# A change to a kernel

A Trainium2 kernel in raw Bass. Each change is traced through the code before it is run; then its result is given, and at the end why.

## The inputs

From the reference program:

~~~python
kernel_name = 'mk_early_fusion_d1_tok_img1024_r4_d3165b'
~~~

The reference program's inputs, by name, type and shape:

~~~text
x: float32 [8, 512, 256, 4]
txt: float32 [8, 128, 256]
L0_tok_weight: float32 [256, 4]
L0_tok_weighted_sum: float32 [256, 256]
L0_attn_W_Q: float32 [16, 64, 256]
L0_attn_b_Q: float32 [16, 64]
L0_attn_W_K: float32 [16, 64, 256]
L0_attn_b_K: float32 [16, 64]
L0_attn_W_V: float32 [16, 64, 256]
L0_attn_b_V: float32 [16, 64]
L0_attn_W_O: float32 [16, 256, 64]
L0_attn_b_O: float32 [256]
L0_ffn_w_gate: float32 [768, 256]
L0_ffn_w_up: float32 [768, 256]
L0_ffn_w_down: float32 [256, 768]
~~~

## The kernel

This version passes the check below. Parts that the changes do not touch are left out, as marked.

~~~python
import concourse.bass as bass
from concourse import mybir
from contextlib import ExitStack
F32, F16, I16, U16 = mybir.dt.float32, mybir.dt.float16, mybir.dt.int16, mybir.dt.uint16
I32, U32 = mybir.dt.int32, mybir.dt.uint32
ALU = mybir.AluOpType
ACT = mybir.ActivationFunctionType
AX = mybir.AxisListType
RMAX = bass.bass_isa.ReduceOp.max
B = 8
T_IMG, T_TXT = 512, 128
T = T_IMG + T_TXT
TT = T // 128
HT = T // 2
D = 256
KT = D // 128
DC = 4
HEADS, DH = 16, 64
HD = HEADS * DH
PAIRS = HEADS // 2
F = 768
FT = F // 128
BLK = 32
NBLK = FT * D // BLK
LN_EPS = 1e-5
QMAX16, QMAX4 = 32767.0, 7.0
W_SCALE = 8.0
M_UNIT = 32768.0
RING = 4
LEAD = 4
UNITS = B * FT
GC = 1024
NG = FT * B * T // GC
DT = 4
ND = B * TT // DT
class Ready:
    def __init__(self, eng, sem, base=0):
        self.eng, self.sem, self.base, self.n = eng, sem, base, 0
    def __call__(self, ins, wait=True):
        self.n += 1
        ins.then_inc(self.sem, 1)
        if wait:
            self.eng.wait_ge(self.sem, self.base + self.n)
def build(nc, xT, txt, ws, wb, wq, wk, wv, wo, bq, bk, bv, bo, w_up, w_gate, w_down, out):
    ctx = ExitStack()
    with ctx:
        sem = lambda name: ctx.enter_context(nc.semaphore(name))
# ... lines 48 to 50 left out
        def place(name, shape, dt, where=None):
            where = at if where is None else where
            n = mybir.dt.size(dt)
            for k in shape[1:]:
                n *= k
            t = nc.alloc_sbuf_tensor_at(name, shape, dt, offset=where[0])
            where[0] += -(-n // 32) * 32
            assert where[0] <= end, (name, where[0])
            return t
        ident = place("ident", [128, 128], F32)
# ... lines 61 to 88 left out
        XB = 2 * KT * T
        x_at = at[0]
        X = place("X", [128, B * XB], F16)
# ... lines 92 to 119 left out
        probs = place("probs", [128, RING, 2, HT], F32, a)
        psum_p = place("psum_p", [128, 2, T], F32, a)
        assert a[0] <= h_at
        o_raw = [place(f"o_raw{i}", [128, T], F32, a) for i in range(2)]
        sums = place("sums", [128, HT], F32, a)
        inv = place("inv", [128, HT], F32, a)
        o_norm = place("o_norm", [128, T], F32, a)
        o_hi = place("o_hi", [128, PAIRS, T], F16, a)
        o_lo = place("o_lo", [128, PAIRS, T], F16, a)
        h2 = place("h2", [128, TT, D], F32, a)
        xn2 = place("xn2", [128, TT, D], F32, a)
        a = [stage_at]
        G = place("G", [128, FT, B * T], F32, a)
# ... lines 133 to 151 left out
        ps = ctx.enter_context(nc.psum_tensor("ps", [128, 8, 512], F32))
        work = [ps[:, 0:2, :], ps[:, 2:4, :]]
# ... lines 154 to 156 left out
        h_dram = nc.dram_tensor("h_scratch", [B, TT, 128, D], F32, kind="Internal").ap()
        u_dram = nc.dram_tensor("u_scratch", [128, FT * B * T], F32, kind="Internal").ap()
        S_SCORE, S_OUT, S_X, S_XI, S_U, S_UM, S_G, S_GM, S_T, S_TM, S_O, S_OM, S_Y, S_TMP, S_RED, S_ALL = (
# ... lines 160 to 172 left out
        work_full = [sem("work0_full"), sem("work1_full")]
        work_free = [sem("work0_free"), sem("work1_free")]
        score_ready, prob_ready, av_done, av_saved = sem("score_ready"), sem("prob_ready"), sem("av_done"), sem("av_saved")
        sum_done, q_hi_ready, k_hi_ready = sem("sum_done"), sem("q_hi_ready"), sem("k_hi_ready")
        prep_chain, qk_ready, nmax_ready, row_chain = sem("prep_chain"), sem("qk_ready"), sem("nmax_ready"), sem("row_chain")
        unit_ready, v_staged = sem("unit_ready"), sem("v_staged")
        v_projected, v_copied = sem("v_projected"), sem("v_copied")
        inverted, o_hi_ready, o_lo_ready = sem("inverted"), sem("o_hi_ready"), sem("o_lo_ready")
        h_loaded, h2_stored, xn2_ready, x2_max = sem("h_loaded"), sem("h2_stored"), sem("xn2_ready"), sem("x2_max")
        red_ready, red_done, scales_ready, scale_chain = sem("red_ready"), sem("red_done"), sem("scales_ready"), sem("scale_chain")
        xh_ready, xl_ready, xq_chain = sem("xh_ready"), sem("xl_ready"), sem("xq_chain")
        unit_done, unit_copied, g_max, u_max, u_stored = sem("unit_done"), sem("unit_copied"), sem("g_max"), sem("u_max"), [sem(f"u_stored{i}") for i in range(3)]
        sq_start = sem("sq_start")
        gq_ready, sg_ready, sq_ready, p_ready, p_max = sem("gq_ready"), sem("sg_ready"), sem("sq_ready"), sem("p_ready"), sem("p_max")
# ... lines 187 to 191 left out
        def n_prob(S, u, h):
            return 20 * (S + 1) + 2 * u + h + 1
        def n_av(S, u):
            return 10 * (S + 1) + u + 1
        def n_sum(S, u, h=1):
            half, j = divmod(u, TT)
            return 16 * (S + 1) + half * 8 + (max(j, 1) - 1) * 2 + h + 1
        def back(S, u, n):
            return (S, u - n) if u >= n else (S - 1, u - n + 10)
        START = [("Q", 0, 0), ("K", 0, 1)] + [("max", k, (1 + k) % 2) for k in range(10)] + [("row", 0, 1), ("Q", 1, 0)]
        TAIL = [("inv", 0, 1), ("sum", 0, 0), ("inv", 1, 0), ("O", 0, 1), ("O", 1, 0), ("O", 2, 1), ("O", 3, 0), ("O", 4, 1),
                ("L", 0, 0), ("L", 1, 1), ("L", 2, 0), ("L", 3, 1), ("L", 4, 0)]
        def counted(order, x, upto=None):
            n = 0
            for name, k, y in order:
                n += x == y
                if (name, k) == upto:
                    break
            return n
        def finishing(s):
            return min(s, 2) if isinstance(s, int) else 2
        def slot_base(x, b, s, last=False):
            per_slot = 8 if x == 0 else 7
            short = (3 if x == 0 else 0)
            per_batch = 8 * per_slot - short + counted(TAIL, x)
            skipped = (0 if s < 7 else (1 - x if s == 7 else 7)) if last else 0
            before = (0, 6)[s] if x == 0 and isinstance(s, int) and s < 2 else per_slot * s - short
            return counted(START, x) + per_batch * b + before - skipped
        def n_work(b, s, use, i=0, last=False):
            x0, x1 = slot_base(0, b, s, last), slot_base(1, b, s, last)
            if use == "sum":
                return 0, x0 + 1
            if use == "inv":
                return 0, x0 + 2
            if use == "max":
                return (0, x0 + finishing(s) + (i + 1) // 2) if i % 2 else (1, x1 + i // 2 + 2)
            if use == "row":
                return 1, x1 + 7
            if use == "Q":
                return 0, x0 + finishing(s) + 6
            return 1, x1 + 1
        def n_tail(b, last, use, i):
            x = {(name, k): y for name, k, y in TAIL}[use, i]
            return x, slot_base(x, b, 8, last) + counted(TAIL, x, (use, i))
        def n_start(use, i=0):
            x = {(name, k): y for name, k, y in START}[use, i]
            return x, counted(START, x, (use, i))
        TAIL_AFTER_SUM = counted(TAIL, 0) - counted(TAIL, 0, ("sum", 0))
        def slots(body, b, last):
            eng = body.eng
            body(b, 0, 0, False)
            body(b, 1, 1, False)
            with eng.Fori(0, 2) as g:
                body(b, 2 + 2 * g, 0, False)
                body(b, 3 + 2 * g, 1, False)
            body(b, 6, 0, last)
            body(b, 7, 1, last)
        block = ctx.enter_context(nc.Block())
        @block.sync
        def _(sp):
            sp.dma_start(ws_sb[:, :, :], ws.rearrange("(k p) o -> p k o", p=128)).then_inc(ws_loaded, 16)
            sp.dma_start(wb_sb[:, :, :], wb.rearrange("d o -> (d o)").unsqueeze(0).to_broadcast([128, DC * D]).rearrange("p (d o) -> p d o", d=DC)
                         ).then_inc(wb_loaded, 16)
            for i in range(4):
                sp.dma_start(xbuf[i][:, :, :, :], xT[0, i]).then_inc(x_loaded[i], 16)
            with sp.Fori(1, B) as b:
                for i in range(4):
                    sp.wait_ge(tok_done, 4 * (b - 1) + i + 1)
                    sp.dma_start(xbuf[i][:, :, :, :], xT[bass.ds(b, 1), i].rearrange("a p k d t -> (a p) k d t")
                                 ).then_inc(x_loaded[i], 16)
            sp.wait_ge(h_stored, 16 * B)
            sp.wait_ge(work_full[0], 1)
            with sp.Fori(0, B) as b:
                sp.wait_ge(h2_stored, 16 * b)
                sp.dma_start(h2[:, :, :], h_dram[bass.ds(b, 1)].rearrange("a j p d -> p (a j) d")).then_inc(h_loaded, 16)
                sp.wait_ge(xn2_ready, TT * (b + 1))
                sp.dma_start(h_dram[bass.ds(b, 1)].rearrange("a j p d -> p (a j) d"), h2[:, :, :]).then_inc(h2_stored, 16)
            with sp.Fori(0, B) as b:
                for f in range(FT):
                    sp.wait_ge(unit_copied, 3 + UNITS + FT * b + f + 1)
                    sp.dma_start(u_dram[:, bass.ds(b * T + f * B * T, T)], ubuf[f % 3][:, :]
                                 ).then_inc(u_stored[f % 3], 16)
            for k in range(3):
                sp.wait_ge(u_stored[k], 16 * 2 * B)
            sp.wait_ge(unit_done, 2 * UNITS)
            for k in range(2):
                sp.dma_start(uin[k][:, :], u_dram[:, k * GC:(k + 1) * GC]).then_inc(u_loaded[k], 16)
            with sp.Fori(1, NG // 2) as c:
                for k in range(2):
                    sp.wait_ge(uq_ready, 2 * (c - 1) + k + 1)
                    sp.dma_start(uin[k][:, :], u_dram[:, bass.ds(c * 2 * GC + k * GC, GC)]).then_inc(u_loaded[k], 16)
            hd = h_dram.rearrange("b j p d -> (b j) p d")
            sp.wait_ge(scales_ready, 3)
            sp.wait_ge(h2_stored, 16 * B)
            with sp.Fori(0, ND // 2) as c:
# ... lines 287 to 291 left out
        def _(pool):
# ... lines 293 to 311 left out
            def pool_slot(b, s, par, last):
                S = 8 * b + s
# ... lines 314 to 334 left out
            def all_max(k):
                width = 2 if k == 2 else 1
                pool.wait_ge(red_ready, k + 1)
                pool.partition_all_reduce(sc[:, 18 + 2 * k:18 + 2 * k + width], sc[:, 30:30 + width], 128, RMAX).then_inc(red_done, 1)
# ... lines 339 to 350 left out
        def _(pe):
            mm = nc.tensor.matmul
            def tok(b, i):
                pe.wait_ge(x_loaded[i], 16 * (b + 1))
                pe.wait_ge(h_copied, 4 * b + i + 1)
                for n in range(KT * DC):
                    k, d = divmod(n, DC)
                    last = mm(ps[:, i, 0:D], xbuf[i][:, k, d, :], w2[:, k, d, :], start=n == 0, stop=n == KT * DC - 1)
                last.then_inc(tok_done, 1)
            def xn_transposes(b):
                for i in range(TT):
                    pe.wait_ge(xn_ready, TT * b + i + 1)
                    pe.wait_ge(x_lo_ready, TT * b + (1 if i == 4 else 0))
                    for k in range(KT):
                        last = nc.tensor.transpose(ps[:, 4 + i % 4, k * 128:(k + 1) * 128], xn[:, i, k * 128:(k + 1) * 128], ident[:, :])
                    last.then_inc(xt_done, 1)
# ... lines 367 to 396 left out
            def use(where, fill):
                x, n = where
                pe.wait_ge(work_free[x], n - 1)
                fill(work[x]).then_inc(work_full[x], 1)
            def project(wi, bb, pair):
                def fill(w):
                    n = 0
                    for k in range(KT):
                        for wt, xs in ((w_hi[wi], (0, 1)), (w_lo[wi], (0,))):
                            lhsT = wt[:, k, bass.ds(pair * 128, 128)]
                            for xp in xs:
                                for half in range(2):
                                    last = mm(w[:, half, 0:HT], lhsT, X[:, bass.ds(bb * XB + (xp * KT + k) * T + half * HT, HT)],
                                              start=n < 2, stop=n >= 10)
                                    n += 1
                    return last
                return fill
            def project_v(bb, j):
                if j > 1:
                    pe.wait_ge(v_copied, TT * bb + j - 1)
                n = 0
                for k in range(KT):
                    for xp, wt in ((0, w_hi[2]), (0, w_lo[2]), (1, w_hi[2])):
                        lhsT = X[:, bass.ds(bb * XB + (xp * KT + k) * T + j * 128, 128)]
                        for c in range(2):
                            last = mm(v_bank[j % 2][:, c, :], lhsT, wt[:, k, c * 512:(c + 1) * 512], start=n < 2, stop=n >= 10)
                            n += 1
                last.then_inc(v_projected, 1)
            def max_tile(par, i):
                def fill(w):
                    t, h = divmod(i, 2)
                    for half in range(2):
                        last = mm(w[:, half, 0:HT], qA[par][:, h, t * 128:(t + 1) * 128], kA[par][:, h, half * HT:(half + 1) * HT],
                                  start=True, stop=True)
                    return last
                return fill
            def max_row(w):
                flat = w.rearrange("p a n -> p (a n)")
                for h in range(2):
                    for t in range(TT):
                        last = mm(flat[64 + 32 * h:65 + 32 * h, t * 128:(t + 1) * 128], nmax16[:, 2 * t + h:2 * t + h + 1], ident16[:, :],
                                  start=True, stop=True)
                return last
            def sum_rows(w):
                for i in range(4):
                    h, half = divmod(i, 2)
                    last = mm(w[32 * i:32 * i + 32, 0, 0:HT], ones[:, :], psum_p[:, h, half * HT:(half + 1) * HT], start=True, stop=True)
                return last
            def spread_inv(w):
                for half in range(2):
                    for h in range(2):
                        row = 32 * (2 * h + half)
                        last = mm(w[64 * h:64 * h + 64, half, 0:HT], ident[:, row:row + 1].to_broadcast([128, DH]), inv[:, :], start=True, stop=True)
                return last
            def out_tile(j):
                def fill(w):
                    n = 0
                    for p in range(PAIRS):
                        for ot, wt in ((o_hi, wo_hi), (o_hi, wo_lo), (o_lo, wo_hi)):
                            last = mm(w[:, 0, 0:D], ot[:, p, j * 128:(j + 1) * 128], wt[:, p, :], start=n == 0, stop=n == 3 * PAIRS - 1)
                            n += 1
                    return last
                return fill
            def xn2_tile(j):
                def fill(w):
                    for k in range(KT):
                        last = nc.tensor.transpose(w[:, 0, k * 128:(k + 1) * 128], xn2[:, j, k * 128:(k + 1) * 128], ident[:, :])
                    return last
                return fill
            def attend(S, par, u):
                half, j = divmod(u, TT)
                if u == 0:
                    pe.wait_ge(v_staged, S + 1)
                    pe.wait_ge(av_saved, S)
                pe.wait_ge(prob_ready, n_prob(S, u, 1))
                for h in range(2):
                    last = mm(av[64 * h:64 * h + 64, half, :], v_pair[par][:, j, 64 * h:64 * h + 64],
                              probs[:, (10 * par + u) % RING, h, :], start=j == 0, stop=j == TT - 1)
                last.then_inc(av_done, 1)
            def pe_slot(b, s, par, last):
                S = 8 * b + s
# ... lines 478 to 481 left out
                def maximum_of(i):
                    if nxt and 0 <= i < 10:
                        use(n_work(b, s, "max", i, last), max_tile(other, i))
                if finish:
                    pe.wait_ge(work_free[1], n_work(b, s - 1, "row", last=last)[1])
                else:
                    pe.wait_ge(v_copied, TT * (b + 1))
                for u in range(10):
                    half, j = divmod(u, TT)
                    for h in range(2):
                        pe.wait_ge(prob_ready, n_prob(*back(S, u, 1), h))
                        mm(score[h], kA[par][:, h, j * 128:(j + 1) * 128], qA[par][:, h, half * HT:(half + 1) * HT], start=True, stop=False)
                        mm(score[h], kB[par][0:65, h, j * 128:(j + 1) * 128], qB[par][0:65, h, half * HT:(half + 1) * HT],
                           start=False, stop=True).then_inc(score_ready, 1)
                    if u == 0 and nxt:
                        use(n_work(b, s, "K", last=last), project(1, b + (s + 1) // 8, (s + 1) % 8))
                    if u == 1 and finish:
                        pe.wait_ge(sum_done, 16 * (S + 1))
                        use(n_work(b, s, "sum", last=last), sum_rows)
                    if u == 2 and finishing(s) == 2:
                        pe.wait_ge(inverted, S - 1)
                        use(n_work(b, s, "inv", last=last), spread_inv)
                    if u == 3 and nxt:
                        pe.wait_ge(qk_ready, S + 2)
                    maximum_of(2 * (u - 3))
                    if u >= 2:
                        attend(S, par, u - 2)
                    elif finish:
# ... lines 510 to 514 left out
                if ahead:
                    use(n_work(b, s, "Q", last=last), project(0, b + (s + 2) // 8, (s + 2) % 8))
            pe_slot.eng = pe
            def pe_tail(b, last):
                attend(8 * b + 7, 1, 8)
                attend(8 * b + 7, 1, 9)
                pe.wait_ge(inverted, 8 * b + 7)
                use(n_tail(b, last, "inv", 0), spread_inv)
                if not last:
                    project_v(b + 1, 0)
                pe.wait_ge(sum_done, 16 * (8 * b + 9))
                use(n_tail(b, last, "sum", 0), sum_rows)
                if not last:
                    pe.wait_ge(av_saved, 8 * (b + 1))
                    project_v(b + 1, 1)
                pe.wait_ge(inverted, 8 * b + 8)
                use(n_tail(b, last, "inv", 1), spread_inv)
                if not last:
                    project_v(b + 1, 2)
                pe.wait_ge(o_lo_ready, 8 * (b + 1))
                for i in range(TT):
                    use(n_tail(b, last, "O", i), out_tile(i))
                if not last:
                    project_v(b + 1, 3)
                    project_v(b + 1, 4)
                for i in range(TT):
                    pe.wait_ge(xn2_ready, TT * b + i + 1)
                    use(n_tail(b, last, "L", i), xn2_tile(i))
# ... lines 543 to 598 left out
        def _(act):
# ... lines 600 to 613 left out
            def copy_h(b, tiles=range(4)):
                for i in tiles:
                    act.wait_ge(tok_done, 4 * b + i + 1)
                    fn(h_all[:, bass.ds(b * TT + i, 1), :].rearrange("p a d -> p (a d)"), ps[:, i, 0:D], ACT.Copy).then_inc(h_copied, 1)
            def split_x(b):
                for i in range(TT):
                    act.wait_ge(xt_done, TT * b + i + 1)
                    dst = X[:, bass.ds(b * XB, KT * T)].rearrange("p (k t) -> p k t", k=KT)[:, :, i * 128:(i + 1) * 128]
                    fn(dst, ps[:, 4 + i % 4, 0:D].rearrange("p (k t) -> p k t", k=KT), ACT.Copy).then_inc(x_hi_ready, 1)
# ... lines 623 to 649 left out
            act.sem_inc(prob_ready, 20)
            def hi_part(dst, wi, sem_hi, where, P, pair, par):
                x, n = where
                act.wait_ge(work_full[x], n)
                for h in range(2):
                    fn(dst[par][0:64, h, :].rearrange("p (a n) -> p a n", a=2), work[x][64 * h:64 * h + 64, :, 0:HT], ACT.Identity,
                       bias=b_scaled[64 * h:64 * h + 64, wi, bass.ds(pair, 1)]).then_inc(sem_hi, 1)
            def move_rows(where, par):
                x, n = where
                act.wait_ge(work_full[x], n)
                for h in range(2):
                    flat = work[x].rearrange("p a n -> p (a n)")
                    ins = fn(qB[par][64:65, h, :], flat[64 + 32 * h:65 + 32 * h, 0:T], ACT.Copy)
                    ins.then_inc(work_free[x] if h else row_chain, 1)
            def copy_v(bb, j):
                act.wait_ge(v_projected, TT * bb + j + 1)
                fn(v_all[:, j, :], v_bank[j % 2].rearrange("p a n -> p (a n)"), ACT.Copy).then_inc(v_copied, 1)
            def o_high(b, pair, where):
                x, n = where
                act.wait_ge(work_free[x], n)
                act.wait_ge(work_full[1], slot_base(1, b, 0) - 2)
                fn(o_hi[:, bass.ds(pair, 1), :].rearrange("p a t -> p (a t)"), o_norm[:, :], ACT.Identity,
                   bias=b_scaled[:, 2, bass.ds(pair, 1)]).then_inc(o_hi_ready, 1)
            def copy_sums(S, where):
                x, n = where
                act.wait_ge(inverted, S)
                act.wait_ge(work_full[x], n)
                fn(sums[:, :], work[x][:, 0, 0:HT], ACT.Copy).then_inc(work_free[x], 1)
            def save_output(S, par):
                act.wait_ge(av_done, n_av(S, 9))
                fn(o_raw[par][:, :].rearrange("p (a n) -> p a n", a=2), av, ACT.Copy).then_inc(av_saved, 1)
            def stage_v(S, pair, par):
                act.wait_ge(av_done, 10 * S)
                act.wait_ge(v_copied, TT * (S // 8 + 1))
                fn(v_pair[par][:, :, :], v_all[:, :, bass.ds(pair * 128, 128)], ACT.Copy).then_inc(v_staged, 1)
            def act_slot(b, s, par, last):
                S = 8 * b + s
# ... lines 687 to 690 left out
                for u in range(10):
# ... lines 692 to 697 left out
                        hi_part(kA, 1, k_hi_ready, n_work(b, s, "K", last=last), S + 1, (s + 1) % 8, other)
                    if u == 1 and finish:
                        copy_sums(S - 1, n_work(b, s, "sum", last=last))
                        save_output(S - 1, other)
                    if u == 5 and not (isinstance(s, int) and s == 7):
                        stage_v(S + 1, s + 1, other)
                    if u == 4 and finishing(s) == 2:
                        o_high(b, s - 2, n_work(b, s, "inv", last=last))
                    if u == 8 and nxt:
                        move_rows(n_work(b, s, "row", last=last), other)
                if ahead:
                    hi_part(qA, 0, q_hi_ready, n_work(b, s, "Q", last=last), S + 2, (s + 2) % 8, par)
            act_slot.eng = act
            def act_tail(b, last):
                save_output(8 * b + 7, 1)
                o_high(b, 6, n_tail(b, last, "inv", 0))
                if not last:
                    act.wait_ge(v_staged, 8 * (b + 1))
                    copy_v(b + 1, 0)
                copy_sums(8 * b + 7, n_tail(b, last, "sum", 0))
                if not last:
                    copy_v(b + 1, 1)
                o_high(b, 7, n_tail(b, last, "inv", 1))
                if not last:
                    for j in range(2, TT):
                        copy_v(b + 1, j)
                    stage_v(8 * (b + 1), 0, 0)
                for i in range(TT):
                    x, n = n_tail(b, last, "L", i)
                    act.wait_ge(work_full[x], n)
                    dst = X32[:, bass.ds(b * (XB // 2), KT * T)].rearrange("p (k t) -> p k t", k=KT)[:, :, i * 128:(i + 1) * 128]
                    fn(dst, work[x][:, 0, 0:D].rearrange("p (k t) -> p k t", k=KT), ACT.Copy).then_inc(work_free[x], 1)
            hi_part(qA, 0, q_hi_ready, n_start("Q", 0), 0, 0, 0)
            hi_part(kA, 1, k_hi_ready, n_start("K", 0), 0, 0, 0)
# ... lines 732 to 742 left out
            def copy_unit(n, f, dst):
                act.wait_ge(unit_done, n + 1)
                fn(dst.rearrange("p (a n) -> p a n", a=2), ps[:, 2 * (f % 3):2 * (f % 3) + 2, 0:HT], ACT.Copy).then_inc(unit_copied, 1)
# ... lines 746 to 779 left out
        def _(dve):
# ... lines 781 to 839 left out
            NORM = 2 + 3 + 4 + 3 + 3
# ... lines 841 to 864 left out
            def normalise(dst, src, ready):
                for j in range(TT):
                    v.tensor_scalar(dst[:, j, :], src(j), bn2[:, j, 0:1], rs[:, 0, j:j + 1], ALU.subtract, ALU.mult).then_inc(ready, 1)
            h_tile = lambda b, j: h_all[:, bass.ds(b * TT + j, 1), :].rearrange("p a d -> p (a d)")
            def stats1(b, between=lambda: None):
                dve.wait_ge(h_copied, 4 * (b + 2))
                dve.wait_ge(xn_ready, TT * b)
                for j in range(TT):
                    ins = v.bn_stats(bn6[:, j, :], h_tile(b, j))
                row_stats(b, ins, between)
            def normalise1(b):
                dve.wait_ge(xt_done, TT * b)
                normalise(xn, lambda j: h_tile(b, j), xn_ready)
            def low_x(b):
                part = lambda hl, j: X[:, bass.ds(b * XB + hl * KT * T, KT * T)].rearrange("p (k t) -> p k t", k=KT)[:, :, j * 128:(j + 1) * 128]
                for j in range(TT):
                    dve.wait_ge(x_hi_ready, TT * b + j + 1)
                    v.tensor_tensor(part(1, j), ps[:, 4 + j % 4, 0:D].rearrange("p (k t) -> p k t", k=KT), part(0, j), ALU.subtract).then_inc(x_lo_ready, 1)
# ... lines 883 to 896 left out
            def low_part(Pq, where, wi, par, pair):
                x, n = where
                hi, sem_hi = ((qA, q_hi_ready), (kA, k_hi_ready))[wi]
                dst, rows = ((qA, slice(64, 128)), (kB, slice(0, 64)))[wi]
                for h in range(2):
                    bias = b_second if h else b_scaled
                    dve.wait_ge(sem_hi, 2 * Pq + h + 1)
                    ins = v.scalar_tensor_tensor(dst[par][rows, h, :].rearrange("p (a n) -> p a n", a=2), work[x][64 * h:64 * h + 64, :, 0:HT],
                                                 bias[0:64, wi, bass.ds(pair, 1)],
                                                 hi[par][0:64, h, :].rearrange("p (a n) -> p a n", a=2), ALU.add, ALU.subtract)
                    ins.then_inc(work_free[x] if h else prep_chain, 1)
                if wi == 0:
                    v.tensor_copy(qB[par][0:64, :, :], qA[par][0:64, :, :]).then_inc(prep_chain, 1)
                else:
                    v.tensor_copy(kA[par][64:128, :, :], kA[par][0:64, :, :]).then_inc(qk_ready, 1)
            def low_parts(Pq, where_q, where_k, par, pair):
                low_part(Pq, where_q, 0, par, pair)
                low_part(Pq, where_k, 1, par, pair)
            def maximum(where, i):
                x, n = where
                dve.wait_ge(work_full[x], n)
                v.tensor_reduce(nmax[:, i:i + 1], work[x][:, :, 0:HT], op=ALU.max, axis=AX.XY, negate=True).then_inc(work_free[x], 1)
            def to_unit(last_where):
                x, n = last_where
                dve.wait_ge(work_free[x], n)
                v.tensor_scalar(nmax16[:, :], nmax[:, :], 1.0 / M_UNIT, None, ALU.mult).then_inc(nmax_ready, 1)
            def invert_sums(where):
                x, n = where
                dve.wait_ge(work_free[x], n)
                v.reciprocal(inv[:, :], sums[:, :]).then_inc(inverted, 1)
            def scale_output(b, pair, par, where):
                x, n = where
                dve.wait_ge(work_full[x], n)
                dve.wait_ge(av_saved, 8 * b + pair + 1)
                dve.wait_ge(o_lo_ready, 8 * b + pair)
                two = lambda t: t.rearrange("p (a n) -> p a n", a=2)
                v.tensor_tensor(two(o_norm[:, :]), two(o_raw[par][:, :]), work[x][:, :, 0:HT], ALU.mult).then_inc(work_free[x], 1)
            def o_low(b, pair):
                dve.wait_ge(o_hi_ready, 8 * b + pair + 1)
                one = lambda t: t[:, bass.ds(pair, 1), :].rearrange("p a t -> p (a t)")
                v.scalar_tensor_tensor(one(o_lo), o_norm[:, :], b_scaled[:, 2, bass.ds(pair, 1)], one(o_hi), ALU.add, ALU.subtract).then_inc(o_lo_ready, 1)
            def dve_slot(b, s, par, last):
                S = 8 * b + s
                nxt = not (last and isinstance(s, int) and s == 7)
                zero = isinstance(s, int) and s == 0
                other = 1 - par
                if nxt and not zero:
                    low_part(S + 1, n_work(b, s - 1, "Q"), 0, other, (s + 1) % 8)
                if nxt:
                    low_part(S + 1, n_work(b, s, "K", last=last), 1, other, (s + 1) % 8)
                if finishing(s) == 2:
                    scale_output(b, s - 2, par, n_work(b, s, "inv", last=last))
                if nxt:
                    for i in range(10):
                        maximum(n_work(b, s, "max", i, last), i)
                        if i == 4 and finishing(s) == 2:
                            o_low(b, s - 2)
                    to_unit(n_work(b, s, "max", 9, last))
                else:
                    o_low(b, s - 2)
                if not zero:
                    invert_sums(n_work(b, s, "sum", last=last))
            dve_slot.eng = dve
            def dve_tail(b, last):
                if not last:
                    low_part(8 * b + 9, n_work(b, 7, "Q"), 0, 1, 1)
                scale_output(b, 6, 0, n_tail(b, last, "inv", 0))
                o_low(b, 6)
                invert_sums(n_tail(b, last, "sum", 0))
                scale_output(b, 7, 1, n_tail(b, last, "inv", 1))
                o_low(b, 7)
                dve.wait_ge(h_loaded, 16 * (b + 1))
                def moments(i):
                    x, n = n_tail(b, last, "O", i)
                    dve.wait_ge(work_free[x], n)
                    return v.bn_stats(bn6[:, i, :], h2[:, i, :])
                for i in range(TT):
                    x, n = n_tail(b, last, "O", i)
                    dve.wait_ge(work_full[x], n)
                    v.scalar_tensor_tensor(h2[:, i, :], work[x][:, 0, 0:D], S_OUT, h2[:, i, :], ALU.mult, ALU.add).then_inc(work_free[x], 1)
                    if i:
                        moments(i - 1)
                row_stats(B + b, moments(TT - 1))
                dve.wait_ge(work_full[0], slot_base(0, b, 0))
                normalise(xn2, lambda j: h2[:, j, :], xn2_ready)
                dve.wait_ge(xn2_ready, TT * (b + 1))
                v.tensor_reduce(xmax[:, bass.ds(b, 1)], xn2[:, :, :], op=ALU.max, axis=AX.XY, apply_absolute_value=True).then_inc(x2_max, 1)
            low_parts(0, n_start("Q", 0), n_start("K", 0), 0, 0)
            for i in range(10):
# ... lines 986 to 995 left out
            def tensor_max(k, parts):
                for n, p in enumerate(parts):
                    ins = v.tensor_reduce(sc[:, 30 + n:31 + n], p, op=ALU.max, axis=AX.X)
                    if n < len(parts) - 1:
                        scale_link(ins, wait=False)
                ins.then_inc(red_ready, 1)
                dve.wait_ge(red_done, k + 1)
                return [sc[:, 18 + 2 * k + n:19 + 2 * k + n] for n in range(len(parts))]
            def quant_scale(top, unit, scale, mult):
                scale_link(v.tensor_scalar(S_TMP, top, unit, 1.0 / QMAX16, ALU.mult, ALU.mult))
                scale_link(v.tensor_scalar(scale, S_TMP, 1e-12, None, ALU.max))
                scale_link(v.reciprocal(S_ALL, scale))
                ins = v.tensor_scalar(mult, S_ALL, unit, None, ALU.mult)
                return ins
# ... lines 1010 to 1014 left out
            for x, k in ((0, 4), (1, 3)):
                dve.wait_ge(work_free[x], n_tail(B - 1, True, "L", k)[1])
            def quantise_x(b):
                dve.wait_ge(xl_ready, b)
                v.tensor_scalar(xq[:, :], X32[:, bass.ds(b * (XB // 2), KT * T)], S_XI, None, ALU.mult).then_inc(xq_chain, 1)
                dve.wait_ge(xq_chain, b + 1)
                part = lambda hl: X[:, bass.ds(b * XB + hl * KT * T, KT * T)]
                v.tensor_copy(part(0), xq[:, :]).then_inc(xh_ready, 1)
                dve.wait_ge(xh_ready, b + 1)
                v.tensor_tensor(part(1), xq[:, :], part(0), ALU.subtract).then_inc(xl_ready, 1)
            def gate_maxima(b, fs):
                for f in fs:
                    n = FT * b + f
                    dve.wait_ge(unit_copied, 3 + n + 1)
                    v.tensor_reduce(gmax[:, bass.ds(n, 1)], G[:, f, bass.ds(b * T, T)], op=ALU.max, axis=AX.X,
                                    apply_absolute_value=True).then_inc(g_max, 1)
            quantise_x(0)
            with dve.Fori(0, B - 1) as b:
                quantise_x(b + 1)
                gate_maxima(b, range(FT))
            gate_maxima(B - 1, range(FT))
            dve.wait_ge(g_max, UNITS)
            top, = tensor_max(1, [gmax[:, :]])
# ... lines 1038 to 1041 left out
            with dve.Fori(0, B) as b:
                for f in range(FT):
                    n = FT * b + f
                    dve.wait_ge(unit_copied, 3 + UNITS + n + 1)
                    v.tensor_reduce(umax[:, bass.ds(n, 1)], ubuf[f % 3][:, :], op=ALU.max, axis=AX.X, apply_absolute_value=True).then_inc(u_max, 1)
                    dve.wait_ge(sg_ready, n + 1)
                    dve.wait_ge(sq_ready, n + 1)
# ... lines 1049 to 1075 left out
            def quantise_o(n, k):
                dve.wait_ge(ol_ready, n)
                dve.wait_ge(y_done, DT * n)
                v.tensor_scalar(oq[:, :, :], G[:, :, bass.ds(n * DT * 128, DT * 128)], S_OM, None, ALU.mult).then_inc(oq_ready, 1)
                dve.wait_ge(oq_ready, n + 1)
                v.tensor_copy(oh[k][:, :, :], oq[:, :, :]).then_inc(oh_ready, 1)
                dve.wait_ge(oh_ready, n + 1)
                v.tensor_tensor(ol[k][:, :, :], oq[:, :, :], oh[k][:, :, :], ALU.subtract).then_inc(ol_ready, 1)
            def results(n, c, k):
                dve.wait_ge(hin_loaded[k], 16 * (c + 1))
                dve.wait_ge(out_stored[k], 16 * c)
                for j in range(DT):
                    dve.wait_ge(y_done, DT * (n + 1) + j + 1)
                    v.scalar_tensor_tensor(yout[k][:, j, :], ps[:, 4 * k + j, 0:D], S_Y, hin[k][:, j, :], ALU.mult, ALU.add).then_inc(y_ready, 1)
# ... lines 1090 to 1098 left out
def kernel(**inputs):
# ... lines 1100 to 1123 left out
    args = [nc.dram_tensor(k, v.shape, mybir.dt.from_np(v.dtype), kind="ExternalInput").ap() for k, v in arrays.items()]
    out = nc.dram_tensor("out", (B, T, D), F32, kind="ExternalOutput").ap()
# ... lines 1126 to 1129 left out
~~~

## The check

Each version is built for the chip and then run in the instruction-level simulator with its race detector on. The run must end, and the outputs must be finite and agree with the reference within bounds. A version can fail by a data race, a semaphore race, a deadlock, NaN or inf, wrong values, a read of memory that it has not written, or a refusal by the build. The simulator fills memory that was never written with NaN and refuses most reads of bytes that still belong to an earlier tile.

## Change 1, to the kernel above

~~~diff
--- before.py
+++ after.py
@@ -123,6 +123,7 @@
         o_raw = [place(f"o_raw{i}", [128, T], F32, a) for i in range(2)]
         sums = place("sums", [128, HT], F32, a)
         inv = place("inv", [128, HT], F32, a)
+        inv_all = place("inv_all", [128, 2, HT], F32, a)
         o_norm = place("o_norm", [128, T], F32, a)
         o_hi = place("o_hi", [128, PAIRS, T], F16, a)
         o_lo = place("o_lo", [128, PAIRS, T], F16, a)
@@ -177,7 +178,8 @@
         prep_chain, qk_ready, nmax_ready, row_chain = sem("prep_chain"), sem("qk_ready"), sem("nmax_ready"), sem("row_chain")
         unit_ready, v_staged = sem("unit_ready"), sem("v_staged")
         v_projected, v_copied = sem("v_projected"), sem("v_copied")
-        inverted, o_hi_ready, o_lo_ready = sem("inverted"), sem("o_hi_ready"), sem("o_lo_ready")
+        inverted, inv_spread, o_normed = sem("inverted"), sem("inv_spread"), sem("o_normed")
+        o_hi_ready, o_lo_ready = sem("o_hi_ready"), sem("o_lo_ready")
         h_loaded, h2_stored, xn2_ready, x2_max = sem("h_loaded"), sem("h2_stored"), sem("xn2_ready"), sem("x2_max")
         red_ready, red_done, scales_ready, scale_chain = sem("red_ready"), sem("red_done"), sem("scales_ready"), sem("scale_chain")
         xh_ready, xl_ready, xq_chain = sem("xh_ready"), sem("xl_ready"), sem("xq_chain")
@@ -199,7 +201,7 @@
         def back(S, u, n):
             return (S, u - n) if u >= n else (S - 1, u - n + 10)
         START = [("Q", 0, 0), ("K", 0, 1)] + [("max", k, (1 + k) % 2) for k in range(10)] + [("row", 0, 1), ("Q", 1, 0)]
-        TAIL = [("inv", 0, 1), ("sum", 0, 0), ("inv", 1, 0), ("O", 0, 1), ("O", 1, 0), ("O", 2, 1), ("O", 3, 0), ("O", 4, 1),
+        TAIL = [("sum", 0, 0), ("O", 0, 1), ("O", 1, 0), ("O", 2, 1), ("O", 3, 0), ("O", 4, 1),
                 ("L", 0, 0), ("L", 1, 1), ("L", 2, 0), ("L", 3, 1), ("L", 4, 0)]
         def counted(order, x, upto=None):
             n = 0
@@ -208,27 +210,26 @@
                 if (name, k) == upto:
                     break
             return n
-        def finishing(s):
-            return min(s, 2) if isinstance(s, int) else 2
+        def n_sums(s):
+            return 0 if isinstance(s, int) and s == 0 else 1
+        def has_output(s):
+            return not (isinstance(s, int) and s < 2)
         def slot_base(x, b, s, last=False):
-            per_slot = 8 if x == 0 else 7
-            short = (3 if x == 0 else 0)
-            per_batch = 8 * per_slot - short + counted(TAIL, x)
+            per_slot = 7
+            short = (1 - x) * n_sums(s)
+            per_batch = 8 * per_slot - (1 - x) + counted(TAIL, x)
             skipped = (0 if s < 7 else (1 - x if s == 7 else 7)) if last else 0
-            before = (0, 6)[s] if x == 0 and isinstance(s, int) and s < 2 else per_slot * s - short
-            return counted(START, x) + per_batch * b + before - skipped
+            return counted(START, x) + per_batch * b + per_slot * s - short - skipped
         def n_work(b, s, use, i=0, last=False):
             x0, x1 = slot_base(0, b, s, last), slot_base(1, b, s, last)
             if use == "sum":
                 return 0, x0 + 1
-            if use == "inv":
-                return 0, x0 + 2
             if use == "max":
-                return (0, x0 + finishing(s) + (i + 1) // 2) if i % 2 else (1, x1 + i // 2 + 2)
+                return (0, x0 + n_sums(s) + (i + 1) // 2) if i % 2 else (1, x1 + i // 2 + 2)
             if use == "row":
                 return 1, x1 + 7
             if use == "Q":
-                return 0, x0 + finishing(s) + 6
+                return 0, x0 + n_sums(s) + 6
             return 1, x1 + 1
         def n_tail(b, last, use, i):
             x = {(name, k): y for name, k, y in TAIL}[use, i]
@@ -236,6 +237,7 @@
         def n_start(use, i=0):
             x = {(name, k): y for name, k, y in START}[use, i]
             return x, counted(START, x, (use, i))
+        SPREAD = 8 * 16
         TAIL_AFTER_SUM = counted(TAIL, 0) - counted(TAIL, 0, ("sum", 0))
         def slots(body, b, last):
             eng = body.eng
@@ -264,6 +266,13 @@
             with sp.Fori(0, B) as b:
                 sp.wait_ge(h2_stored, 16 * b)
                 sp.dma_start(h2[:, :, :], h_dram[bass.ds(b, 1)].rearrange("a j p d -> p (a j) d")).then_inc(h_loaded, 16)
+                with sp.Fori(0, PAIRS) as p:
+                    sp.wait_ge(inverted, 8 * b + p + 1)
+                    for h in range(2):
+                        for half in range(2):
+                            row = 32 * (2 * h + half)
+                            for k in range(2):
+                                sp.dma_start(inv_all[64 * h + 32 * k:64 * h + 32 * k + 32, half, :], inv[row:row + 32, :]).then_inc(inv_spread, 16)
                 sp.wait_ge(xn2_ready, TT * (b + 1))
                 sp.dma_start(h_dram[bass.ds(b, 1)].rearrange("a j p d -> p (a j) d"), h2[:, :, :]).then_inc(h2_stored, 16)
             with sp.Fori(0, B) as b:
@@ -442,12 +451,6 @@
                     h, half = divmod(i, 2)
                     last = mm(w[32 * i:32 * i + 32, 0, 0:HT], ones[:, :], psum_p[:, h, half * HT:(half + 1) * HT], start=True, stop=True)
                 return last
-            def spread_inv(w):
-                for half in range(2):
-                    for h in range(2):
-                        row = 32 * (2 * h + half)
-                        last = mm(w[64 * h:64 * h + 64, half, 0:HT], ident[:, row:row + 1].to_broadcast([128, DH]), inv[:, :], start=True, stop=True)
-                return last
             def out_tile(j):
                 def fill(w):
                     n = 0
@@ -498,9 +501,6 @@
                     if u == 1 and finish:
                         pe.wait_ge(sum_done, 16 * (S + 1))
                         use(n_work(b, s, "sum", last=last), sum_rows)
-                    if u == 2 and finishing(s) == 2:
-                        pe.wait_ge(inverted, S - 1)
-                        use(n_work(b, s, "inv", last=last), spread_inv)
                     if u == 3 and nxt:
                         pe.wait_ge(qk_ready, S + 2)
                     maximum_of(2 * (u - 3))
@@ -518,8 +518,6 @@
             def pe_tail(b, last):
                 attend(8 * b + 7, 1, 8)
                 attend(8 * b + 7, 1, 9)
-                pe.wait_ge(inverted, 8 * b + 7)
-                use(n_tail(b, last, "inv", 0), spread_inv)
                 if not last:
                     project_v(b + 1, 0)
                 pe.wait_ge(sum_done, 16 * (8 * b + 9))
@@ -527,8 +525,6 @@
                 if not last:
                     pe.wait_ge(av_saved, 8 * (b + 1))
                     project_v(b + 1, 1)
-                pe.wait_ge(inverted, 8 * b + 8)
-                use(n_tail(b, last, "inv", 1), spread_inv)
                 if not last:
                     project_v(b + 1, 2)
                 pe.wait_ge(o_lo_ready, 8 * (b + 1))
@@ -664,9 +660,8 @@
             def copy_v(bb, j):
                 act.wait_ge(v_projected, TT * bb + j + 1)
                 fn(v_all[:, j, :], v_bank[j % 2].rearrange("p a n -> p (a n)"), ACT.Copy).then_inc(v_copied, 1)
-            def o_high(b, pair, where):
-                x, n = where
-                act.wait_ge(work_free[x], n)
+            def o_high(b, pair):
+                act.wait_ge(o_normed, 8 * b + pair + 1)
                 act.wait_ge(work_full[1], slot_base(1, b, 0) - 2)
                 fn(o_hi[:, bass.ds(pair, 1), :].rearrange("p a t -> p (a t)"), o_norm[:, :], ACT.Identity,
                    bias=b_scaled[:, 2, bass.ds(pair, 1)]).then_inc(o_hi_ready, 1)
@@ -701,8 +696,8 @@
                         save_output(S - 1, other)
                     if u == 5 and not (isinstance(s, int) and s == 7):
                         stage_v(S + 1, s + 1, other)
-                    if u == 4 and finishing(s) == 2:
-                        o_high(b, s - 2, n_work(b, s, "inv", last=last))
+                    if u == 4 and has_output(s):
+                        o_high(b, s - 2)
                     if u == 8 and nxt:
                         move_rows(n_work(b, s, "row", last=last), other)
                 if ahead:
@@ -710,14 +705,14 @@
             act_slot.eng = act
             def act_tail(b, last):
                 save_output(8 * b + 7, 1)
-                o_high(b, 6, n_tail(b, last, "inv", 0))
+                o_high(b, 6)
                 if not last:
                     act.wait_ge(v_staged, 8 * (b + 1))
                     copy_v(b + 1, 0)
                 copy_sums(8 * b + 7, n_tail(b, last, "sum", 0))
                 if not last:
                     copy_v(b + 1, 1)
-                o_high(b, 7, n_tail(b, last, "inv", 1))
+                o_high(b, 7)
                 if not last:
                     for j in range(2, TT):
                         copy_v(b + 1, j)
@@ -920,17 +915,16 @@
                 x, n = last_where
                 dve.wait_ge(work_free[x], n)
                 v.tensor_scalar(nmax16[:, :], nmax[:, :], 1.0 / M_UNIT, None, ALU.mult).then_inc(nmax_ready, 1)
-            def invert_sums(where):
+            def invert_sums(S, where):
                 x, n = where
                 dve.wait_ge(work_free[x], n)
+                dve.wait_ge(inv_spread, SPREAD * S)
                 v.reciprocal(inv[:, :], sums[:, :]).then_inc(inverted, 1)
-            def scale_output(b, pair, par, where):
-                x, n = where
-                dve.wait_ge(work_full[x], n)
+            def scale_output(b, pair, par):
+                dve.wait_ge(inv_spread, SPREAD * (8 * b + pair + 1))
                 dve.wait_ge(av_saved, 8 * b + pair + 1)
                 dve.wait_ge(o_lo_ready, 8 * b + pair)
-                two = lambda t: t.rearrange("p (a n) -> p a n", a=2)
-                v.tensor_tensor(two(o_norm[:, :]), two(o_raw[par][:, :]), work[x][:, :, 0:HT], ALU.mult).then_inc(work_free[x], 1)
+                v.tensor_tensor(o_norm[:, :], o_raw[par][:, :], inv_all[:, :, :].rearrange("p a n -> p (a n)"), ALU.mult).then_inc(o_normed, 1)
             def o_low(b, pair):
                 dve.wait_ge(o_hi_ready, 8 * b + pair + 1)
                 one = lambda t: t[:, bass.ds(pair, 1), :].rearrange("p a t -> p (a t)")
@@ -944,26 +938,26 @@
                     low_part(S + 1, n_work(b, s - 1, "Q"), 0, other, (s + 1) % 8)
                 if nxt:
                     low_part(S + 1, n_work(b, s, "K", last=last), 1, other, (s + 1) % 8)
-                if finishing(s) == 2:
-                    scale_output(b, s - 2, par, n_work(b, s, "inv", last=last))
+                if has_output(s):
+                    scale_output(b, s - 2, par)
                 if nxt:
                     for i in range(10):
                         maximum(n_work(b, s, "max", i, last), i)
-                        if i == 4 and finishing(s) == 2:
+                        if i == 4 and has_output(s):
                             o_low(b, s - 2)
                     to_unit(n_work(b, s, "max", 9, last))
                 else:
                     o_low(b, s - 2)
                 if not zero:
-                    invert_sums(n_work(b, s, "sum", last=last))
+                    invert_sums(S - 1, n_work(b, s, "sum", last=last))
             dve_slot.eng = dve
             def dve_tail(b, last):
                 if not last:
                     low_part(8 * b + 9, n_work(b, 7, "Q"), 0, 1, 1)
-                scale_output(b, 6, 0, n_tail(b, last, "inv", 0))
+                scale_output(b, 6, 0)
                 o_low(b, 6)
-                invert_sums(n_tail(b, last, "sum", 0))
-                scale_output(b, 7, 1, n_tail(b, last, "inv", 1))
+                invert_sums(8 * b + 7, n_tail(b, last, "sum", 0))
+                scale_output(b, 7, 1)
                 o_low(b, 7)
                 dve.wait_ge(h_loaded, 16 * (b + 1))
                 def moments(i):
@@ -1028,6 +1022,7 @@
                     dve.wait_ge(unit_copied, 3 + n + 1)
                     v.tensor_reduce(gmax[:, bass.ds(n, 1)], G[:, f, bass.ds(b * T, T)], op=ALU.max, axis=AX.X,
                                     apply_absolute_value=True).then_inc(g_max, 1)
+            dve.wait_ge(h2_stored, 16 * B)
             quantise_x(0)
             with dve.Fori(0, B - 1) as b:
                 quantise_x(b + 1)
~~~

### Trace

1. The diff by hunk.
- Layout: `inv_all` [128, 2, 320] F32, 2560 bytes, placed after `inv`. `o_norm`, `o_hi`, `o_lo`, `h2` and `xn2` move up by 2560.
- Semaphores: `inv_spread` and `o_normed` are new.
- Order tables: `("inv",0,1)` and `("inv",1,0)` leave `TAIL`. `finishing` becomes `n_sums` and `has_output`; `slot_base` and `n_work` are recounted; `SPREAD = 128`.
- SP: inner loop over `PAIRS`, eight DMAs from `inv` to `inv_all` per pair.
- PE: `spread_inv`, its uses and its waits on `inverted` go, in slot and tail.
- ACT: `o_high` waits on `o_normed`.
- DVE: `invert_sums` waits `SPREAD * S`; `scale_output` reads `inv_all`; new wait on `h2_stored` before `quantise_x(0)`.

2. Counts on work[0]. `START` gives x=0: Q0, five odd maxima, Q1 = 7. Slot 0 has 5 maxima + Q = 6; every later slot has sum + 5 + Q = 7. `slot_base(0,b,1)` adds 7-1 = 6, s=2 adds 13, s=8 adds 55. New `TAIL` on x=0: sum, O1, O3, L0, L2, L4 = 6. `per_batch` = 56-1+6 = 61, and 6+49+6 = 61. In slot 0, max 1 is x0+0+1 and Q is x0+6; in slot 3, sum x0+1, max 1 x0+2, Q x0+7. A register s takes `n_sums` = 1, right for s ≥ 2. `n_work(b, s - 1, "Q")` with s=1 gives x0+6, matching slot 0.

3. Counts on work[1]. Slot: K, five even maxima, row = 7, with `short` = 0. `TAIL`: O0, O2, O4, L1, L3 = 5. `per_batch` = 56+5 = 61. In the last batch, x=0 loses Q in slot 6 (skipped 1 at s=7) and 5 maxima + Q in slot 7 (skipped 7 at s=8); x=1 loses 7 in slot 7. The tail then starts at +48 for x=0 (6+5·7+6+1) and +49 for x=1. The formulas give 55-7 = 48 and 56-7 = 49.

4. Does `slot_base(1, b, 0) - 2` in `o_high` still mean O4? After O4 on x=1 come only L1 and L3, so it does. MATMULs complete in program order, so O4 full covers O0 to O3, and new `o_hi` writes follow the old reads. `work_full[0] >= slot_base(0,b,0)` still names L4 for the `xn2` rewrite. `TAIL_AFTER_SUM` falls from 6 to 5 by computation; its readers are left out.

5. Are the copied rows right? `sum_rows` fills rows 32i..32i+31 for i = 2h+half, with the all-equal result of `ones`. The DMAs take rows 32*(2h+half) onto partitions 64h+32k, k=0,1, column block `half`. For h=1, half=0: rows 64..95 to partitions 64..95 and 96..127, block 0. That matches the removed matmul, which broadcast row 64 to partitions 64..127. All 128 × 2 × 320 elements are written. Both DMA sides are [32, 320] F32 in SBUF; no PSUM is involved. The flattened `inv_all` is [128, 640], the same order as `o_raw`, and both DVE inputs start at partition 0.

6. Can a wait pass on a partial count of `inv_spread`? Eight DMAs at 16 make 128. Pair n starts only after `inverted >= n+1`, and `invert_sums(n)` waits 128n. At that point only completed spreads have counted. `scale_output` for n waits 128(n+1), before DVE can issue `invert_sums(n+1)`, so no increment of a later spread can stand in. Calls: slot s passes S-1, the tail passes 8b+7. Slot 1 of b=0 waits 0; slot 2 waits 128; tail of b=0 waits 896; slot 1 of b=1 waits 1024. The last total is 8192.

7. `inv` rewrite against the DMA reads: the 128n wait includes completion of every earlier reading DMA, which closes it.

8. `inv_all` rewrite against `scale_output(n-1)`. In DVE slot s, `scale_output(s-2)` is followed by `o_low(s-2)`, which waits `o_hi_ready`; ACT raised that after waiting `o_normed`. `invert_sums(S-1)` comes after `o_low`, in the `else` branch as well. In the tail: scale 6, low 6, invert 7, scale 7, low 7. Each spread's permission therefore follows completion of the preceding reader through semaphores, not only through DVE order.

9. `o_norm` and `o_raw`. `o_high` waits `o_normed >= 8b+pair+1`, one increment per pair. The next `o_norm` write waits `o_lo_ready`. `save_output(S-1)` overwrites `o_raw[other]`, last read for pair S-3. ACT waited for that read in `o_high` at u=4 of slot S-1. Pair 7 is covered by the tail's `o_high(b, 7)` and pair 6 by the one before it.

10. Removed PE waits. The u=2 use held PE until sums were freed; now max 1 waits for that same free count. In the tail, `project_v(b+1,0)` still follows `attend` u=9, which waits for the last probability; v_bank 1 still follows `av_saved`; j=2 still waits `v_copied`. `out_tile` still waits `o_lo_ready`, 8(b+1). PE no longer reads `inv`, so nothing of it needs the lost waits. The bank assignment of `v_bank` is left out.

11. Is there a cycle through SP? In batch b SP waits `h2_stored` 16b, whose store follows `xn2_ready` 5b from the previous DVE tail. It then issues the h2 load and needs `inverted`. DVE slot 2 needs 128(8b+1), produced from slot 1's inversion. In the tail, sum on work[0] needs Q of slot 7 freed: that is DVE's first tail act. `copy_sums` follows `o_high(6)`, which needs scale 6, whose spread stems from slot 7. Scale 7 needs invert 7, then SP's eighth trip, with nothing waiting on later SP work. SP then reaches the `xn2_ready` wait. Every wait finds its producer earlier.

12. Moved bytes. SP has passed `h_stored` 16B before it writes `inv_all`, and `inverted` follows DVE's early work. At the end `h2` and `xn2` reach 2560 bytes further. Could the stage after them now overwrite `h2` while its last store reads it? The new `dve.wait_ge(h2_stored, 16 * B)` orders `xq` writes, and everything dependent on `xh_ready`, after that store. SP's last store depends on `xn2_ready` alone, so this wait ends. Placements after `G`, early weight loads and the total against `end` are left out; no sum can be formed.

13. Hidden users of `finishing` or `"inv"` cannot be excluded by sight, but every printed use was replaced and the unseen parts are stated to be untouched by the change.

14. Weighing. No printed count is off, each new buffer has a completion wait on both sides, and no cycle appears. The riskiest new access is the DMA write of `inv_all` while the previous pair may be read; the `o_hi_ready` wait in `o_low` before `invert_sums` closes it. What remains is the shifted overlay of `h2` and `xn2` with unseen buffers, for which the added `h2_stored` wait speaks. The forecast is a pass.

Verdict before the run: it passes the check (chance of passing: 80 in 100).

### Result

The version passed the check.

## Why change 1 passed

A near version failed with a data race:

~~~text
RaceCondition: Single-core race (core 0)
WRITE(xq_136) without proper synchronization with prior op READ(h2_130) that updates h2_stored to 128, but this WRITE only waited on h2_stored >= 112. The prior op is SDMA packets on HWDGE queue of SP (qSPDynamicHW) engines 0,1,2,3,4,5,6,7,8,9,10,11,12,13,14,15 (#561 on engine 0).
[cut]
~~~

From that version to this one:

~~~diff
--- before.py
+++ after.py
@@ -268,5 +268,4 @@
                 sp.dma_start(h2[:, :, :], h_dram[bass.ds(b, 1)].rearrange("a j p d -> p (a j) d")).then_inc(h_loaded, 16)
                 with sp.Fori(0, PAIRS) as p:
-                    sp.wait_ge(o_normed, 8 * b + p)
                     sp.wait_ge(inverted, 8 * b + p + 1)
                     for h in range(2):
@@ -1024,4 +1023,5 @@
                     v.tensor_reduce(gmax[:, bass.ds(n, 1)], G[:, f, bass.ds(b * T, T)], op=ALU.max, axis=AX.X,
                                     apply_absolute_value=True).then_inc(g_max, 1)
+            dve.wait_ge(h2_stored, 16 * B)
             quantise_x(0)
             with dve.Fori(0, B - 1) as b:
~~~

The change could most easily have broken where the bytes of `h2` are reused. `inv_all` takes 2 × 320 × 4 = 2560 bytes below `h2`, so `h2` moves up. The placement of `xq` is left out, but the message of the near version shows that `h2` now shares bytes with it.

The last `h_dram` store still reads `h2` after `xn2_ready` reaches `TT * B`, while DVE goes on to `quantise_x(0)`, which writes `xq`. This version puts `dve.wait_ge(h2_stored, 16 * B)`, a wait for 128, before that write.

Without that line the near version raced. Its message names WRITE(`xq_136`) against READ(`h2_130`), with `h2_stored` at 128 needed and only 112 waited. The 112 is inherited: DVE waited `h_loaded` 128, and SP issued that eighth load after `sp.wait_ge(h2_stored, 16 * b)` with b = 7. Nothing told DVE that the eighth store had finished reading.

The deciding rule is in the message and in the Trainium skill's DMA page: the full completion count of a DMA shows that it is done, and a smaller count does not. That the old layout kept `xq` clear of the bytes being stored is likely, not shown.

The spread is also closed. `o_low` waits `o_hi_ready`, which follows `o_normed`, before `invert_sums` lets SP rewrite `inv_all`, and `SPREAD * S` counts whole spreads only.

On a chip. No chip run of this version is shown, and a pass in the simulator leaves that open.

The trace in hindsight. The forecast was right. Step 12 decided it: it asked whether the moved `h2` could be overwritten while its last store reads it, and closed this with the added `h2_stored` wait. The near version's message confirms that question. The recount agrees: 61 uses per batch on each work buffer, last-batch tails at +48 and +49, `TAIL_AFTER_SUM` from 6 to 5, and 64 × 128 = 8192 for `inv_spread`.

Step 14 ranked the `inv_all` rewrite as the riskiest access, with the `h2` overlay second. Steps 4, 10, 12 and 13 leaned on left-out lines: readers of `TAIL_AFTER_SUM`, the `v_bank` assignment, placements, and unseen users of `finishing`. The pass settles these for the simulator.

To carry over. When a new buffer shifts later ones in an overlaid SBUF region, check the last DMA that reads each shifted buffer against the first writer of the next stage, and where the two share bytes, make sure that the writer follows that DMA's completion, as here by a wait for its final completion count, since here a count inherited through the load covers only the store before it.
